# Attention pipeline lags and issue order, earlier value-window loads, and a separate semaphore for the output-projection weights

A Trainium2 kernel in raw Bass, reviewed for correctness before it was run.

## The reference

~~~python
import numpy as np
import jax
import jax.numpy as jnp
def _softmax(x, axis=-1):
    return jax.nn.softmax(x, axis=axis)
def _gelu(x):
    return jax.nn.gelu(x, approximate=True)
def _silu(x):
    return jax.nn.silu(x)
def _sigmoid(x):
    return jax.nn.sigmoid(x)
def _layernorm(x, axis=-1, eps=1e-05):
    m = jnp.mean(x, axis=axis, keepdims=True)
    v = jnp.var(x, axis=axis, keepdims=True)
    return (x - m) / jnp.sqrt(v + eps)
def _scatter_add(tgt, idx, src, axis=0):
    return tgt.at[idx].add(src)
def _segment_sum(src, seg, n):
    return jax.ops.segment_sum(src, seg, n)
kernel_name = 'mk_seq_preln_d1_jaxref_r8_751520'
def setup_inputs(seed: int=0):
    np.random.seed(seed)
    _w = jnp.asarray
    def _L0_attn_setup():
        import jax, jax.numpy as jnp
        import numpy as np
        import math
        D = 128
        H = 16
        KVH = 4
        HD = D // H
        W = 32
        N = 64
        DTR = 64
        SE = 512
        CD = D // 8
        B = 1
        L = 256
        def _forward(x, ln_g, ln_b, w_xproj, w_dt, b_dt, A_log, D_ssm, w_ssm_out, wq, wk, wv, wo, rel_bias, w_wm, b_wm, episodic, w_dc1, b_dc1, w_dc2, b_dc2, w_imp, b_imp, w_conv, b_conv):
            Bq, Lq, Dq = x.shape
            rw = jnp.asarray([0.2, 0.45, 0.15, 0.2], x.dtype)
            mu = x.mean(-1, keepdims=True)
            var = ((x - mu) ** 2).mean(-1, keepdims=True)
            xn = (x - mu) * jax.lax.rsqrt(var + 1e-05) * ln_g + ln_b
            xp = xn @ w_xproj
            dt_in, Bs, Cs = (xp[..., :DTR], xp[..., DTR:DTR + N], xp[..., DTR + N:])
            delta = jax.nn.softplus(dt_in @ w_dt + b_dt)
            A = -jnp.exp(A_log)
            def step(h, t):
                dt, bt, ct, xt = t
                h = jnp.exp(dt[:, :, None] * A) * h + (dt * xt)[:, :, None] * bt[:, None, :]
                return (h, jnp.einsum('bdn,bn->bd', h, ct))
            h0 = jnp.zeros((Bq, Dq, N), x.dtype)
            _, ysT = jax.lax.scan(step, h0, (delta.transpose(1, 0, 2), Bs.transpose(1, 0, 2), Cs.transpose(1, 0, 2), xn.transpose(1, 0, 2)))
            ssm_out = (ysT.transpose(1, 0, 2) + x * D_ssm) @ w_ssm_out
            q = (x @ wq).reshape(Bq, Lq, H, HD).transpose(0, 2, 1, 3)
            k = (x @ wk).reshape(Bq, Lq, KVH, HD).transpose(0, 2, 1, 3)
            v = (x @ wv).reshape(Bq, Lq, KVH, HD).transpose(0, 2, 1, 3)
            rep = H // KVH
            k = jnp.repeat(k, rep, axis=1)
            v = jnp.repeat(v, rep, axis=1)
            nb = Lq // W
            qb = q.reshape(Bq, H, nb, W, HD)
            kp = jnp.pad(k, ((0, 0), (0, 0), (W, W), (0, 0))).reshape(Bq, H, nb + 2, W, HD)
            vp = jnp.pad(v, ((0, 0), (0, 0), (W, W), (0, 0))).reshape(Bq, H, nb + 2, W, HD)
            k3 = jnp.concatenate([kp[:, :, i:i + nb] for i in range(3)], axis=3)
            v3 = jnp.concatenate([vp[:, :, i:i + nb] for i in range(3)], axis=3)
            scores = jnp.einsum('bhnqd,bhnkd->bhnqk', qb, k3) / math.sqrt(HD)
            qi = jnp.arange(W)
            kj = jnp.arange(3 * W)
            rel = kj[None, :] - W - qi[:, None]
            win_mask = jnp.abs(rel) <= W
            kglob = (jnp.arange(nb)[:, None] - 1) * W + kj[None, :]
            pad_mask = (kglob >= 0) & (kglob < Lq)
            bias = rel_bias[jnp.clip(rel + W, 0, 2 * W)].transpose(2, 0, 1)
            scores = scores + bias[None, :, None, :, :]
            mask = win_mask[None, :, :] & pad_mask[:, None, :]
            scores = jnp.where(mask[None, None], scores, jnp.asarray(-1000000000.0, scores.dtype))
            attn = jax.nn.softmax(scores, axis=-1)
            ao = jnp.einsum('bhnqk,bhnkd->bhnqd', attn, v3)
            ao = ao.reshape(Bq, H, Lq, HD).transpose(0, 2, 1, 3).reshape(Bq, Lq, Dq)
            attn_out = ao @ wo
            kernel = w_conv.T[:, None, :]
            xc = jax.lax.conv_general_dilated(x, kernel, (1,), [(3, 0)], dimension_numbers=('NWC', 'WIO', 'NWC'), feature_group_count=Dq)
            conv_out = jax.nn.silu(xc + b_conv)
            wm = x @ w_wm + b_wm
            dec = jax.nn.gelu(episodic @ w_dc1 + b_dc1, approximate=False) @ w_dc2 + b_dc2
            es = jnp.einsum('bld,sd->bls', x, dec[0]) / math.sqrt(Dq)
            eo = jax.nn.softmax(es, axis=-1) @ dec[0]
            mem_out = wm + 0.3 * eo
            return x + rw[0] * attn_out + rw[1] * ssm_out + rw[2] * conv_out + rw[3] * mem_out
        key = jax.random.key(seed)
        ks = jax.random.split(key, 20)
        def rn(k, shape, s=0.02):
            return jax.random.normal(k, shape, jnp.float32) * s
        return dict(x=jax.random.normal(ks[0], (B, L, D), jnp.float32), ln_g=jnp.ones((D,), jnp.float32), ln_b=jnp.zeros((D,), jnp.float32), w_xproj=rn(ks[1], (D, DTR + 2 * N)), w_dt=rn(ks[2], (DTR, D)), b_dt=jnp.zeros((D,), jnp.float32), A_log=jnp.log(jnp.tile(jnp.arange(1, N + 1, dtype=jnp.float32), (D, 1))), D_ssm=jnp.ones((D,), jnp.float32), w_ssm_out=rn(ks[3], (D, D)), wq=rn(ks[4], (D, D)), wk=rn(ks[5], (D, KVH * HD)), wv=rn(ks[6], (D, KVH * HD)), wo=rn(ks[7], (D, D)), rel_bias=rn(ks[8], (2 * W + 1, H), 0.01), w_wm=rn(ks[9], (D, D)), b_wm=jnp.zeros((D,), jnp.float32), episodic=rn(ks[10], (1, SE, CD)), w_dc1=rn(ks[11], (CD, D // 2)), b_dc1=jnp.zeros((D // 2,), jnp.float32), w_dc2=rn(ks[12], (D // 2, D)), b_dc2=jnp.zeros((D,), jnp.float32), w_imp=rn(ks[13], (D, 1)), b_imp=jnp.zeros((1,), jnp.float32), w_conv=rn(ks[14], (D, 4), 0.1), b_conv=jnp.zeros((D,), jnp.float32))
    _L0_attn_in = _L0_attn_setup()
    def _L0_ffn_setup():
        import jax, jax.numpy as jnp
        import numpy as np
        INT4_QMAX = 7.0
        def simulate_quantize_int4(w):
            scale = jnp.max(jnp.abs(w)) / INT4_QMAX
            q = jnp.clip(jnp.round(w / scale), -8.0, 7.0)
            return q * scale
        key = jax.random.key(seed)
        k_x, k_w, k_bias, k_a, k_b = jax.random.split(key, 5)
        d_in, features, rank = (128, 128, 16)
        x = jax.random.normal(k_x, (4, 1024, d_in), dtype=jnp.float32)
        kernel = jax.random.normal(k_w, (d_in, features), dtype=jnp.float32)
        bias = jax.random.normal(k_bias, (features,), dtype=jnp.float32)
        a = jax.random.normal(k_a, (d_in, rank), dtype=jnp.float32) * (1.0 / np.sqrt(d_in))
        b = jax.random.normal(k_b, (rank, features), dtype=jnp.float32) * 0.01
        return {'x': x, 'kernel': kernel, 'bias': bias, 'a': a, 'b': b}
    _L0_ffn_in = _L0_ffn_setup()
    _d = {'L0_attn_x': _L0_attn_in['x'], 'L0_attn_ln_g': _L0_attn_in['ln_g'], 'L0_attn_ln_b': _L0_attn_in['ln_b'], 'L0_attn_w_xproj': _L0_attn_in['w_xproj'], 'L0_attn_w_dt': _L0_attn_in['w_dt'], 'L0_attn_b_dt': _L0_attn_in['b_dt'], 'L0_attn_A_log': _L0_attn_in['A_log'], 'L0_attn_D_ssm': _L0_attn_in['D_ssm'], 'L0_attn_w_ssm_out': _L0_attn_in['w_ssm_out'], 'L0_attn_wq': _L0_attn_in['wq'], 'L0_attn_wk': _L0_attn_in['wk'], 'L0_attn_wv': _L0_attn_in['wv'], 'L0_attn_wo': _L0_attn_in['wo'], 'L0_attn_rel_bias': _L0_attn_in['rel_bias'], 'L0_attn_w_wm': _L0_attn_in['w_wm'], 'L0_attn_b_wm': _L0_attn_in['b_wm'], 'L0_attn_episodic': _L0_attn_in['episodic'], 'L0_attn_w_dc1': _L0_attn_in['w_dc1'], 'L0_attn_b_dc1': _L0_attn_in['b_dc1'], 'L0_attn_w_dc2': _L0_attn_in['w_dc2'], 'L0_attn_b_dc2': _L0_attn_in['b_dc2'], 'L0_attn_w_imp': _L0_attn_in['w_imp'], 'L0_attn_b_imp': _L0_attn_in['b_imp'], 'L0_attn_w_conv': _L0_attn_in['w_conv'], 'L0_attn_b_conv': _L0_attn_in['b_conv'], 'L0_ffn_kernel': _L0_ffn_in['kernel'], 'L0_ffn_bias': _L0_ffn_in['bias'], 'L0_ffn_a': _L0_ffn_in['a'], 'L0_ffn_b': _L0_ffn_in['b']}
    _x0 = _d['L0_attn_x']
    _d['L0_attn_x'] = jax.random.normal(jax.random.fold_in(jax.random.key(seed), 1), (8, 512, 128), dtype=_x0.dtype)
    del _x0
    return _d
def reference(L0_attn_x, L0_attn_ln_g, L0_attn_ln_b, L0_attn_w_xproj, L0_attn_w_dt, L0_attn_b_dt, L0_attn_A_log, L0_attn_D_ssm, L0_attn_w_ssm_out, L0_attn_wq, L0_attn_wk, L0_attn_wv, L0_attn_wo, L0_attn_rel_bias, L0_attn_w_wm, L0_attn_b_wm, L0_attn_episodic, L0_attn_w_dc1, L0_attn_b_dc1, L0_attn_w_dc2, L0_attn_b_dc2, L0_attn_w_imp, L0_attn_b_imp, L0_attn_w_conv, L0_attn_b_conv, L0_ffn_kernel, L0_ffn_bias, L0_ffn_a, L0_ffn_b):
    def _L0_attn_ref(x, ln_g, ln_b, w_xproj, w_dt, b_dt, A_log, D_ssm, w_ssm_out, wq, wk, wv, wo, rel_bias, w_wm, b_wm, episodic, w_dc1, b_dc1, w_dc2, b_dc2, w_imp, b_imp, w_conv, b_conv):
        import jax, jax.numpy as jnp
        import numpy as np
        import math
        D = 128
        H = 16
        KVH = 4
        HD = D // H
        W = 32
        N = 64
        DTR = 64
        SE = 512
        CD = D // 8
        B = 1
        L = 256
        def _forward(x, ln_g, ln_b, w_xproj, w_dt, b_dt, A_log, D_ssm, w_ssm_out, wq, wk, wv, wo, rel_bias, w_wm, b_wm, episodic, w_dc1, b_dc1, w_dc2, b_dc2, w_imp, b_imp, w_conv, b_conv):
            Bq, Lq, Dq = x.shape
            rw = jnp.asarray([0.2, 0.45, 0.15, 0.2], x.dtype)
            mu = x.mean(-1, keepdims=True)
            var = ((x - mu) ** 2).mean(-1, keepdims=True)
            xn = (x - mu) * jax.lax.rsqrt(var + 1e-05) * ln_g + ln_b
            xp = xn @ w_xproj
            dt_in, Bs, Cs = (xp[..., :DTR], xp[..., DTR:DTR + N], xp[..., DTR + N:])
            delta = jax.nn.softplus(dt_in @ w_dt + b_dt)
            A = -jnp.exp(A_log)
            def step(h, t):
                dt, bt, ct, xt = t
                h = jnp.exp(dt[:, :, None] * A) * h + (dt * xt)[:, :, None] * bt[:, None, :]
                return (h, jnp.einsum('bdn,bn->bd', h, ct))
            h0 = jnp.zeros((Bq, Dq, N), x.dtype)
            _, ysT = jax.lax.scan(step, h0, (delta.transpose(1, 0, 2), Bs.transpose(1, 0, 2), Cs.transpose(1, 0, 2), xn.transpose(1, 0, 2)))
            ssm_out = (ysT.transpose(1, 0, 2) + x * D_ssm) @ w_ssm_out
            q = (x @ wq).reshape(Bq, Lq, H, HD).transpose(0, 2, 1, 3)
            k = (x @ wk).reshape(Bq, Lq, KVH, HD).transpose(0, 2, 1, 3)
            v = (x @ wv).reshape(Bq, Lq, KVH, HD).transpose(0, 2, 1, 3)
            rep = H // KVH
            k = jnp.repeat(k, rep, axis=1)
            v = jnp.repeat(v, rep, axis=1)
            nb = Lq // W
            qb = q.reshape(Bq, H, nb, W, HD)
            kp = jnp.pad(k, ((0, 0), (0, 0), (W, W), (0, 0))).reshape(Bq, H, nb + 2, W, HD)
            vp = jnp.pad(v, ((0, 0), (0, 0), (W, W), (0, 0))).reshape(Bq, H, nb + 2, W, HD)
            k3 = jnp.concatenate([kp[:, :, i:i + nb] for i in range(3)], axis=3)
            v3 = jnp.concatenate([vp[:, :, i:i + nb] for i in range(3)], axis=3)
            scores = jnp.einsum('bhnqd,bhnkd->bhnqk', qb, k3) / math.sqrt(HD)
            qi = jnp.arange(W)
            kj = jnp.arange(3 * W)
            rel = kj[None, :] - W - qi[:, None]
            win_mask = jnp.abs(rel) <= W
            kglob = (jnp.arange(nb)[:, None] - 1) * W + kj[None, :]
            pad_mask = (kglob >= 0) & (kglob < Lq)
            bias = rel_bias[jnp.clip(rel + W, 0, 2 * W)].transpose(2, 0, 1)
            scores = scores + bias[None, :, None, :, :]
            mask = win_mask[None, :, :] & pad_mask[:, None, :]
            scores = jnp.where(mask[None, None], scores, jnp.asarray(-1000000000.0, scores.dtype))
            attn = jax.nn.softmax(scores, axis=-1)
            ao = jnp.einsum('bhnqk,bhnkd->bhnqd', attn, v3)
            ao = ao.reshape(Bq, H, Lq, HD).transpose(0, 2, 1, 3).reshape(Bq, Lq, Dq)
            attn_out = ao @ wo
            kernel = w_conv.T[:, None, :]
            xc = jax.lax.conv_general_dilated(x, kernel, (1,), [(3, 0)], dimension_numbers=('NWC', 'WIO', 'NWC'), feature_group_count=Dq)
            conv_out = jax.nn.silu(xc + b_conv)
            wm = x @ w_wm + b_wm
            dec = jax.nn.gelu(episodic @ w_dc1 + b_dc1, approximate=False) @ w_dc2 + b_dc2
            es = jnp.einsum('bld,sd->bls', x, dec[0]) / math.sqrt(Dq)
            eo = jax.nn.softmax(es, axis=-1) @ dec[0]
            mem_out = wm + 0.3 * eo
            return x + rw[0] * attn_out + rw[1] * ssm_out + rw[2] * conv_out + rw[3] * mem_out
        return _forward(x, ln_g, ln_b, w_xproj, w_dt, b_dt, A_log, D_ssm, w_ssm_out, wq, wk, wv, wo, rel_bias, w_wm, b_wm, episodic, w_dc1, b_dc1, w_dc2, b_dc2, w_imp, b_imp, w_conv, b_conv)
    def _L0_ffn_ref(x, kernel, bias, a, b):
        import jax, jax.numpy as jnp
        import numpy as np
        INT4_QMAX = 7.0
        def simulate_quantize_int4(w):
            scale = jnp.max(jnp.abs(w)) / INT4_QMAX
            q = jnp.clip(jnp.round(w / scale), -8.0, 7.0)
            return q * scale
        w = simulate_quantize_int4(kernel)
        y = jnp.einsum('bsd,df->bsf', x, w) + bias
        lora = jnp.einsum('bsr,rf->bsf', jnp.einsum('bsd,dr->bsr', x, a), b)
        return y + lora
    x = L0_attn_x
    x = x + _L0_attn_ref(_layernorm(x, axis=-1), L0_attn_ln_g, L0_attn_ln_b, L0_attn_w_xproj, L0_attn_w_dt, L0_attn_b_dt, L0_attn_A_log, L0_attn_D_ssm, L0_attn_w_ssm_out, L0_attn_wq, L0_attn_wk, L0_attn_wv, L0_attn_wo, L0_attn_rel_bias, L0_attn_w_wm, L0_attn_b_wm, L0_attn_episodic, L0_attn_w_dc1, L0_attn_b_dc1, L0_attn_w_dc2, L0_attn_b_dc2, L0_attn_w_imp, L0_attn_b_imp, L0_attn_w_conv, L0_attn_b_conv)
    x = x + _L0_ffn_ref(_layernorm(x, axis=-1), L0_ffn_kernel, L0_ffn_bias, L0_ffn_a, L0_ffn_b)
    return x
_drawn_inputs = setup_inputs
def setup_inputs(seed=0):
    import zlib
    import numpy as np
    out = dict(_drawn_inputs(seed))
    spreads = {'L0_attn_ln_g': (1.0, 0.6),
     'L0_attn_ln_b': (0.0, 0.8),
     'L0_attn_b_dt': (0.0, 0.8),
     'L0_attn_D_ssm': (1.0, 0.6),
     'L0_attn_b_wm': (0.0, 0.723),
     'L0_attn_b_dc1': (0.0, 2.0),
     'L0_attn_b_dc2': (0.0, 2.0),
     'L0_attn_b_conv': (0.0, 2.0)}
    factors = {'L0_attn_w_xproj': 3.333,
     'L0_attn_w_dt': 8.0,
     'L0_attn_A_log': 8.0,
     'L0_attn_wq': 8.0,
     'L0_attn_wk': 8.0,
     'L0_attn_wv': 8.0,
     'L0_attn_wo': 8.0,
     'L0_attn_rel_bias': 64.0,
     'L0_attn_episodic': 64.0,
     'L0_attn_w_dc1': 64.0,
     'L0_attn_w_dc2': 22.906,
     'L0_attn_w_conv': 7.839,
     'L0_ffn_a': 8.0,
     'L0_ffn_b': 8.0,
     'L0_attn_w_wm': 3.52}
    for name, (base, spread) in spreads.items():
        noise = np.random.default_rng([zlib.crc32(name.encode()), seed]).standard_normal(out[name].shape)
        drawn = base * np.exp(spread * noise) if base else spread * noise
        out[name] = jnp.asarray(drawn.astype(out[name].dtype))
    for name, factor in factors.items():
        out[name] = (out[name] * factor).astype(out[name].dtype)
    return out
~~~

## The kernel before

This version passed the check below.

Parts that the change does not touch are left out, as marked.

~~~python
from contextlib import ExitStack
import concourse.bass as bass
from concourse import mybir
F32 = mybir.dt.float32
BF16 = mybir.dt.bfloat16
ALU = mybir.AluOpType
ACT = mybir.ActivationFunctionType
AX = mybir.AxisListType
NB = 8
L = 512
D = 128
NT = L // 128
H, KVH, HD = 16, 4, 8
REP = H // KVH
W = 32
NBLK = L // W
HALO = W
LP = L + 2 * HALO
NS = 64
DTR = 64
SE = 512
CD = 16
TAPS = 4
RANK = 16
EPS = 1e-5
MASKED = -1.0e9
BIG = 3.0e38
UNITS = D // 2
PAIRS = UNITS // 2
GROUPS = UNITS // 4
RW_ATTN, RW_SSM, RW_CONV, RW_MEM, MEM_MIX = 0.2, 0.45, 0.15, 0.2, 0.3
ROUND = 12582912.0
RELPAD = 160
PRE = {n: i for i, n in enumerate(["xaT", "xnT", "dtpre", "v", "B", "C", "q", "k"])}
MEM = {n: i for i, n in enumerate(["es0", "pt0", "conv", "es1", "es2", "pt1", "es3", "pt2", "pt3"])}
TAIL = {n: i for i, n in enumerate(["proj", "back", "zT", "ffn"])}
N_PRE, N_MEM, N_TAIL = len(PRE), len(MEM), len(TAIL)
JOB_AT = {13: ("t", "back"), 15: ("p", "xaT"), 17: ("p", "xnT"), 19: ("p", "dtpre"), 21: ("p", "v"),
          23: ("t", "zT"), 26: ("t", "ffn"), 30: ("m", "es0"), 34: ("p", "B"), 35: ("p", "C"), 37: ("m", "pt0"),
          40: ("m", "conv"), 43: ("m", "es1"), 47: ("m", "es2"), 51: ("m", "pt1"), 53: ("m", "es3"),
          57: ("m", "pt2"), 59: ("m", "pt3"), 60: ("p", "q"), 62: ("p", "k")}
EMPTY_LAG = 0
LAST_PROJECT = {60: (0, 1), 61: (2, 3), 62: (4, 5)}
JOB_SLOT = {name: s for s, (_, name) in JOB_AT.items()}
AT = {
    "reduce": 3, "y_copy": 5, "project": 1, "proj_copy": 12, "residual": 14, "aggr2": 16, "root2": 17,
    "normalise2": 20, "ffn": 25, "output": 29,
    "ln_stats": 0, "ln_aggr": 2, "ln_root": 4, "ln_apply": 11, "scale_xn": 12, "softplus_exp": 20,
    "softplus_logs": 21, "lost": 22, "log1p": 23, "dt": 24, "u": 25, "high": 28, "r": 30,
    "mid": 33, "lo": 35,
    "tanh": 40, "gate": 42,
}
SETUP_AT = 5
ROWS_AT = {"store": 15, "rows": 14}
VALUE_DMA_AT = {3: (0, 1, 2, 3, 4, 5), 4: (6, 7, 8), 5: (9, 10, 11)}
PART_DMA_AT = {16: 0, 18: 1, 20: 2}
M_MAX_LAG, M_EXP_LAG, M_INV_LAG, M_DIAG_LAG = 2, 3, 4, 5
SCORES_AT = {6 + 3 * k: k for k in range(NBLK)}
BIAS_LAG, EXP_LAG, INV_LAG, PT_LAG, PT_COPY_LAG, PV_LAG, RAW_COPY_LAG, TURN_LAG, NORM_LAG = 2, (3, 4), 8, 6, 6, 8, 8, 10, 11
TURN_AHEAD = 3
AHEAD = 2
def block_at(s, lag):
    return SCORES_AT.get(s - lag)
def memory_tile_at(s, lag):
    fam, name = JOB_AT.get(s - lag, ("", ""))
    return int(name[2]) if name[:2] == "es" else None
LN = {n: i + 1 for i, n in enumerate(
    ["stats", "aggr", "ve", "nm", "r", "nb", "vr", "vrr", "ve2", "r2", "xa", "xn"])}
N_LN = len(LN)
SLOTS = 4
U_SLOTS = 2
POOL_Q = 3
UNIT_PAIRS = UNITS // 2
N_PARTS_DMA = 9
SP = {n: i + 1 for i, n in enumerate(
    ["abs", "relu", "exp", "sum", "less", "ln", "lost", "log1p", "dt", "u", "hi", "r", "mid", "lo"])}
N_SP = len(SP)
CV = {n: i + 1 for i, n in enumerate(["v", "tanh", "cs"])}
N_CV = len(CV)
L2 = {n: i + 1 for i, n in enumerate(["x1", "stats", "aggr", "ve", "nm", "r", "nb", "z"])}
N_L2 = len(L2)
N_PROJ = 3 + 4 + REP
N_V_DMA = 12
def hybrid_block_kernel(nc, x, ln_g, ln_b, w_xproj, w_dt, b_dt, A_log, D_ssm, w_ssm_out, wq, wk, wv,
# ... lines 85 to 87 left out
    with ctx:
        def sb(name, shape, dt=F32):
            return ctx.enter_context(nc.sbuf_tensor(name, shape, dt))
        def sem(name):
            return ctx.enter_context(nc.semaphore(name))
        bank = [ctx.enter_context(nc.psum_tensor(f"bank{i}", [128, 512], F32)) for i in range(8)]
# ... lines 94 to 162 left out
        dt_rows = nc.dram_tensor("dt_rows", [2, D, L], F32, kind="Internal").ap()
        decay = sb("decay", [128, POOL_Q, L])
        wide = [sb(f"wide{c}", [128, 2, L]) for c in range(SLOTS)]
        u_rows = nc.dram_tensor("u_rows", [2, 32, L], F32, kind="Internal").ap()
# ... lines 167 to 169 left out
        v_tok = sb("v_tok", [128, NT, KVH, HD])
        q4 = sb("q4", [128, NBLK, REP, W])
        k4 = sb("k4", [128, KVH, LP])
        vw = sb("vw", [3 * W, NBLK, KVH, HD])
        hst = sb("hst", [128, 8, L])
        prod = sb("prod", [128, 8, L])
# ... lines 176 to 182 left out
        ao_raw = sb("ao_raw", [128, 2, 128])
        ao_q = sb("ao_q", [128, NBLK, KVH * HD])
        aoT = sb("aoT", [128, 4, REP, W])
        mmx = sb("mmx", [128, NT])
# ... lines 187 to 199 left out
        vz = sb("vz", [128, NT])
        rz = sb("rz", [128, NT])
        nmz = sb("nmz", [128, NT])
        nbz = sb("nbz", [128, NT])
        zT, z = fT, outb
        x_in = [sem(f"x_in{i}") for i in range(2)]
        w_first, w_in = sem("w_first"), sem("w_in")
        a_in = sem("a_in")
        rel_out, bias_in = sem("rel_out"), sem("bias_in")
        bias_done = sem("bias_done")
        pool_zeros = sem("pool_zeros")
        w_scaled = sem("w_scaled")
        const_ready = sem("const_ready")
        pt_clean = sem("pt_clean")
        init = sem("init")
        u_ready = sem("u_ready")
        exp_done, dbx_done, scan_done = sem("exp_done"), sem("dbx_done"), sem("scan_done")
        prod_done, red_done, y_evac = sem("prod_done"), sem("red_done"), sem("y_evac")
        s_ready, s_max = sem("s_ready"), sem("s_max")
        p_exp, p_inv = sem("p_exp"), sem("p_inv")
        pt_ready, pt_evac, pv_ready, raw_evac = sem("pt_ready"), sem("pt_evac"), sem("pv_ready"), sem("raw_evac")
        turned, ao_norm, heads_ready, heads_evac = sem("turned"), sem("ao_norm"), sem("heads_ready"), sem("heads_evac")
        wo_clean = sem("wo_clean")
        ready = {f: sem(f"{f}_job_ready") for f in "pmt"}
        done = {f: sem(f"{f}_job_done") for f in "pmt"}
        ln_step, sp_step, cv_step, l2_step = sem("ln_step"), sem("sp_step"), sem("cv_step"), sem("l2_step")
        parts_in, v_in = sem("parts_in"), sem("v_in")
        rows_out = sem("rows_out")
        wide_in = [sem(f"wide_in{c}") for c in range(SLOTS)]
        urows_out, gbx_done = sem("urows_out"), sem("gbx_done")
        uwide_in = [sem(f"uwide_in{c}") for c in range(U_SLOTS)]
        head_tables = sem("head_tables")
        delta_weight = sem("delta_weight")
        m_max, m_exp, m_inv, m_diag = sem("m_max"), sem("m_exp"), sem("m_inv"), sem("m_diag")
        out_ready, out_done = sem("out_ready"), sem("out_done")
        COUNT = {"p": N_PRE, "m": N_MEM, "t": N_TAIL}
        INDEX = {"p": PRE, "m": MEM, "t": TAIL}
        def wait(eng, s, value):
            if isinstance(value, int) and value <= 0:
                return
            eng.wait_ge(s, value)
        def job_count(fam, B, name):
            return B * COUNT[fam] + INDEX[fam][name] + 1
        def column(v):
            return v.rearrange("(p a) -> p a", a=1)
# ... lines 245 to 260 left out
        INIT = {n: i + 1 for i, n in enumerate(
# ... lines 262 to 265 left out
        N_FIRST_DMA, N_W_DMA, N_WO_DMA = 13, 14, 16
# ... lines 267 to 291 left out
        def _(sp):
# ... lines 293 to 333 left out
            def body(B, p):
                for m in range(UNIT_PAIRS):
# ... lines 336 to 344 left out
                    if m == ROWS_AT["store"] and not first(B):
                        store(B - 1, 1 - p)
                    if m in VALUE_DMA_AT and not first(B):
                        window_values(B, VALUE_DMA_AT[m])
                    if not last(B):
                        if m == ROWS_AT["rows"]:
                            store_rows(B + 1, 1 - p)
                        if m in PART_DMA_AT:
                            spread_parts(sp, B + 1, 1 - p, PART_DMA_AT[m])
            def load_weights():
                n = 0
                for dst, src in ((bconv_col, column(b_conv)), (bwm_col, column(b_wm)), (bdc2_col, column(b_dc2)),
                                 (wconv_s[:, :], w_conv),
                                 (epi[:, :, :], episodic[0].rearrange("(c p) k -> p c k", p=128)),
                                 (w_dc1_s[:, :], w_dc1), (bdc1_col[:, :], column(b_dc1)), (w_dc2_s[:, :], w_dc2),
                                 (wf[:, :], ffn_w), (fa[:, :], ffn_a), (fb[:, :], ffn_b),
                                 (bias_row[:, :], ffn_bias.rearrange("(a n) -> a n", a=1)),
                                 (w_ssm[:, :], w_ssm_out), (w_x[:, :], w_wm)):
                    sp.dma_start(dst, src).then_inc(w_in, 16)
                    n += 1
                assert n == N_W_DMA
            def load_output_weights():
                sp.wait_ge(wo_clean, 1)
                for c in range(4):
                    for g in range(KVH):
                        sp.dma_start(wo4[32 * c + g * HD:32 * c + g * HD + HD, c, :, :],
                                     wo[g * REP * HD:(g + 1) * REP * HD, :].rearrange("(r h) e -> h r e", r=REP)) \
                            .then_inc(w_in, 16)
            def window_values(B, which):
                wait(sp, done["p"], job_count("p", B, "v"))
                if first(B):
                    sp.wait_ge(const_ready, 3)
                else:
                    wait(sp, u_ready, B * POOL_Q * GROUPS + 3)
                for j, m in (divmod(n, 4) for n in which):
                    blocks = [n for n in range(NBLK) if 0 <= n - 1 + j < NBLK and (n - 1 + j) % 4 == m]
                    t0 = (blocks[0] - 1 + j) // 4
                    sp.dma_start(vw[32 * j:32 * j + 32, blocks[0]:blocks[-1] + 1:4, :, :]
                                 .rearrange("p n g h -> p n (g h)"),
                                 v_tok[32 * m:32 * m + 32, t0:t0 + len(blocks), :, :]
                                 .rearrange("p t g h -> p t (g h)")).then_inc(v_in, 16)
            def bias_out():
                sp.wait_ge(init, INIT["rel_c"])
                sp.dma_start(rel_dram, relpad[:, :].unsqueeze(1).to_broadcast([H, W, RELPAD])).then_inc(rel_out, 16)
            def bias_back():
                sp.wait_ge(rel_out, 16)
                flat = rel_dram.rearrange("h q k -> (h q k)")
                for r in range(REP):
                    src = bass.AP(flat.tensor, flat.offset + r * W * RELPAD + W,
                                  [[RELPAD - 1, W], [REP * W * RELPAD, KVH], [1, 3 * W]])
                    sp.dma_start(bias3[r * W:(r + 1) * W, 1, :, :], src).then_inc(bias_in, 16)
            def front(B, p):
# ... lines 397 to 404 left out
                for m in range(U_SLOTS):
                    widen_u(B, p, m)
                for at in VALUE_DMA_AT.values():
                    window_values(B, at)
                load_output_weights()
            def store(B, p):
                wait(sp, out_ready, B + 1)
                dst = out[B] if isinstance(B, int) else out[bass.ds(B, 1)].rearrange("a l d -> (a l) d")
                sp.dma_start(dst.rearrange("(t p) d -> p t d", p=128), outb[:, :, :]).then_inc(out_done, 16)
            run_batches(sp, front, body, store)
            sp.wait_ge(out_done, 16 * NB + 1)
        @block.scalar
        def _(act):
            def decay_rates():
                act.wait_ge(init, INIT["rel_t"])
                for j in range(2):
                    ins = nc.scalar.activation(A_rep[64 * j:64 * j + 64, :],
                                               bank[2][64 * j:64 * j + 64, 0:D].rearrange("p (g j) -> p g j", j=2)[:, :, j],
                                               ACT.Exp)
                ins.then_inc(init, 1)
                act.wait_ge(init, INIT["A_e"])
                nc.scalar.activation(A_rep[:, :], A_rep[:, :], ACT.Copy, scale=-1.0).then_inc(init, 1)
                nc.scalar.activation(relpad[:, W:W + 2 * W + 1], bank[3][0:H, 0:2 * W + 1], ACT.Copy,
                                     scale=-1.0).then_inc(init, 1)
            def setup_step(s):
                if s == 0:
                    act.wait_ge(w_in, 16 * (N_W_DMA + N_WO_DMA))
                    act.wait_ge(init, INIT["epi_t"])
                    nc.scalar.activation(epiT, jobP[0:CD, :], ACT.Copy).then_inc(init, 1)
                if s == 1:
                    act.wait_ge(init, INIT["hid"])
                    nc.scalar.activation(hidT, jobP[0:64, :], ACT.Gelu, bias=bdc1_col[:, :]).then_inc(init, 1)
                if s == 2:
                    act.wait_ge(init, INIT["dec"])
                    nc.scalar.activation(decT, jobP[:, :], ACT.Identity, bias=bdc2_col).then_inc(init, 1)
                    act.wait_ge(init, INIT["dec_c"])
                    nc.scalar.activation(decTs[:, :], decT, ACT.Copy, scale=float(D) ** -0.5).then_inc(init, 1)
                if s == 3:
                    act.wait_ge(init, INIT["dec_t"])
                    nc.scalar.activation(dec_m[:, :, :].rearrange("p c d -> p (c d)"), jobP[:, :], ACT.Copy,
                                         scale=RW_MEM * MEM_MIX).then_inc(init, 1)
                    nc.scalar.activation(wf_abs[:, :], wf[:, :], ACT.Abs).then_inc(init, 1)
                if s == 5:
                    act.wait_ge(init, INIT["w_bc"])
                    nc.scalar.activation(wsc[:, 0:1], jobP[:, 0:1], ACT.Copy).then_inc(init, 1)
                if s == 6:
                    act.wait_ge(init, INIT["fa_t"])
                    nc.scalar.activation(faT[:, :], jobP[0:RANK, 0:D], ACT.Copy).then_inc(init, 1)
            def ln_apply(B):
# ... lines 454 to 563 left out
            def probabilities(B, k, half):
                if half == 0:
                    wait(act, s_max, B * NBLK + k + 1)
                    wait(act, pt_ready, B * NBLK + k - 1)
                    wait(act, p_inv, B * NBLK + k - 3)
                for g in (2 * half, 2 * half + 1):
                    ins = nc.scalar.activation(prob[:, k % 2, g, :], s_sb[:, k % 2, g, :], ACT.Exp,
# ... lines 571 to 574 left out
            def probT_copy(B, k):
                wait(act, pt_ready, B * NBLK + k + 1)
                wait(act, pv_ready, B * NBLK + k)
                nc.scalar.activation(probT[:, :, :].rearrange("p g t -> p (g t)"), ptP[0:3 * W, :], ACT.Copy) \
                    .then_inc(pt_evac, 1)
            def raw_copy(B, k):
                wait(act, pv_ready, B * NBLK + k + 1)
                wait(act, turned, B * NBLK + k - 1)
                nc.scalar.activation(ao_raw[:, k % 2, :], ptP[:, 0:128], ACT.Copy).then_inc(raw_evac, 1)
            def heads_copy(B):
# ... lines 585 to 629 left out
            def body(B, p):
                for s in range(UNITS):
# ... lines 632 to 646 left out
                    for half in range(2):
                        k = block_at(s, EXP_LAG[half])
                        if k is not None:
                            probabilities(B, k, half)
                    k = block_at(s, PT_COPY_LAG)
                    if k is not None:
                        probT_copy(B, k)
                    k = block_at(s, RAW_COPY_LAG)
                    if k is not None:
                        raw_copy(B, k)
                    t = memory_tile_at(s, M_EXP_LAG)
                    if t is not None:
                        mem_exp(B, t)
                    t = memory_tile_at(s, M_DIAG_LAG)
                    if t is not None:
                        mem_diag(B, t)
                    if s - EMPTY_LAG in JOB_AT:
# ... lines 664 to 683 left out
                heads_copy(B)
                y_copy(B)
                proj_copy(B)
                normalise2(B)
                zT_copy(B)
            run_batches(act, front, body, tail)
        @block.tensor
        def _(pe):
            mm = nc.tensor.matmul
            def transposes(srcs, rows, step, job=jobP):
                for c, src in enumerate(srcs):
                    ins = nc.tensor.transpose(job[0:rows, c * step:(c + 1) * step], src, ident[:, :])
                return ins
            pe.sem_inc(heads_ready, 1)
            pe.wait_ge(const_ready, 1)
            pe.wait_ge(a_in, 16 * 3)
            nc.tensor.transpose(bank[2][:, 0:D], alog2[:, :, :].rearrange("p j n -> p (j n)"), ident[:, :]).then_inc(init, 1)
            nc.tensor.transpose(bank[3][0:H, 0:2 * W + 1], rel_raw[:, :], ident[0:2 * W + 1, 0:2 * W + 1]).then_inc(init, 1)
            pe.wait_ge(w_first, 16 * N_FIRST_DMA)
            nc.tensor.transpose(bank[0][0:DTR, 0:D], w_dti[:, :], ident[:, :]).then_inc(delta_weight, 1)
            def setup_step(s):
                if s == 0:
                    pe.wait_ge(w_in, 16 * (N_W_DMA + N_WO_DMA))
                    wait(pe, done["p"], job_count("p", 0, "v"))
                    transposes([epi[:, c, :] for c in range(4)], CD, 128).then_inc(init, 1)
                if s == 1:
                    pe.wait_ge(init, INIT["epi_c"])
                    mm(jobP[0:64, :], w_dc1_s[:, :], epiT, start=True, stop=True).then_inc(init, 1)
                if s == 2:
                    pe.wait_ge(init, INIT["gelu"])
                    mm(jobP[:, :], w_dc2_s[:, :], hidT, start=True, stop=True).then_inc(init, 1)
                if s == 3:
                    pe.wait_ge(init, INIT["dec_s"])
                    transposes([decT[:, c * 128:(c + 1) * 128] for c in range(4)], 128, 128).then_inc(init, 1)
                if s == 4:
                    pe.wait_ge(init, INIT["w_max"])
                    nc.tensor.transpose(jobP[0:1, 0:D], wmax[:, :], ident[:, :]).then_inc(init, 1)
                if s == 5:
                    pe.wait_ge(init, INIT["w_max1"])
                    mm(jobP[:, 0:1], ones_row[:, :], wmax1[:, :], start=True, stop=True).then_inc(init, 1)
                if s == 6:
                    pe.wait_ge(init, INIT["w_q3"])
                    nc.tensor.transpose(jobP[0:RANK, 0:D], fa[:, :], ident[:, :]).then_inc(init, 1)
                if s == 7:
                    pe.wait_ge(init, INIT["fa_c"])
                    mm(jobP[:, 0:D], faT[:, :], fb[:, :], start=True, stop=True).then_inc(init, 1)
                if s == 8:
                    pe.wait_ge(init, INIT["W2"])
                    pe.wait_ge(w_scaled, 4)
            before = [None]
            def fill(fam, B, name):
                if before[0] is not None:
                    f, b, n = before[0]
                    wait(pe, done[f], job_count(f, b, n))
            def filled(ins, fam, B, name):
                ins.then_inc(ready[fam], 1)
                before[0] = (fam, B, name)
            def pre_job(name, B, p, front=False):
                job = job_bank(front, name)
                if not front:
                    fill("p", B, name)
                elif PRE[name] >= 4:
                    pe.wait_ge(done["p"], PRE[name] - 3)
                if name == "xaT":
                    wait(pe, ln_step, B * N_LN + LN["xa"])
                    ins = transposes([xa[:, t, :] for t in range(NT)], 128, 128, job)
                elif name == "xnT":
                    wait(pe, ln_step, B * N_LN + LN["xn"])
                    ins = transposes([xn[:, t, :] for t in range(NT)], 128, 128, job)
                elif name == "dtpre":
                    wait(pe, done["p"], job_count("p", B, "xnT"))
                    ins = mm(job[:, :], w_delta[:, :], xnT[:, :], start=True, stop=True)
# ... lines 756 to 799 left out
            def scores(B, p, k):
                if k == 0:
                    wait(pe, done["p"], job_count("p", B, "k"))
                wait(pe, s_max, B * NBLK + k)
                wait(pe, ao_norm, B * NBLK + max(0, k - TURN_AHEAD))
                mm(sP[:, 0:KVH * 3 * W], q4[:, k, :, :].rearrange("p r q -> p (r q)"), k4[:, :, k * W:k * W + 3 * W],
                   start=True, stop=True).then_inc(s_ready, 1)
            def prob_transposes(B, k):
                wait(pe, p_exp, B * NBLK + k + 1)
                wait(pe, raw_evac, B * NBLK + k)
                if k == 0:
                    wait(pe, heads_evac, B)
# ... lines 812 to 814 left out
            def values(B, p, k):
                if k == 0:
                    wait(pe, v_in, (B + 1) * 16 * N_V_DMA)
                wait(pe, pt_evac, B * NBLK + k + 1)
                for g in range(KVH):
                    ins = mm(ptP[32 * g:32 * g + HD, 0:128], vw[:, k, g, :], probT[:, g, :], start=True, stop=True)
                ins.then_inc(pv_ready, 1)
            def turn(B, k):
                wait(pe, raw_evac, B * NBLK + k + 1)
                wait(pe, ao_norm, B * NBLK + k)
                nc.tensor.transpose(sP[:, KVH * 3 * W:], ao_raw[:, k % 2, :], ident[:, :]).then_inc(turned, 1)
            def heads(B):
                wait(pe, ao_norm, (B + 1) * NBLK)
                transposes([ao_q[:, 4 * a:4 * a + 4, :].rearrange("p k c -> p (k c)") for a in range(4)], 128, 128, ptP) \
                    .then_inc(heads_ready, 1)
# ... lines 830 to 889 left out
                else:
                    ins = ffn_half(1)
                filled(ins, "t", B, name)
            def body(B, p):
                before[0] = ("p", B, "k")
                for s in range(UNITS):
                    if s + AHEAD < UNITS:
                        unit_u(B, p, s + AHEAD)
                    elif not last(B):
                        unit_u(B + 1, 1 - p, s + AHEAD - UNITS)
                    if first(B):
                        setup_step(s - SETUP_AT)
                    else:
                        if s == AT["reduce"]:
                            reduce_group(B - 1, GROUPS - 1)
                        if 0 <= s - AT["project"] < N_PROJ:
                            project(B - 1, 1 - p, s - AT["project"])
                    if s >= AT["reduce"] + 4 and (s - AT["reduce"]) % 4 == 0:
                        reduce_group(B, (s - AT["reduce"]) // 4 - 1)
                    k = block_at(s, 0)
                    if k is not None:
                        scores(B, p, k)
                    k = block_at(s, PT_LAG)
                    if k is not None:
                        prob_transposes(B, k)
                    k = block_at(s, PV_LAG)
                    if k is not None:
                        values(B, p, k)
                    k = block_at(s, TURN_LAG)
                    if k is not None:
                        turn(B, k)
                    if s == UNITS - 1:
                        heads(B)
                    for tap in range(TAPS):
                        if s == JOB_SLOT["conv"] - 1 + tap // 2:
                            conv_tap(B, p, tap)
                    fam, name = JOB_AT.get(s, ("", ""))
                    if s == AT["ffn"] and not first(B):
                        ffn_begin(B - 1)
                    if fam == "t" and not first(B):
                        tail_job(name, B - 1, 1 - p)
                    if fam == "p" and not last(B):
                        pre_job(name, B + 1, 1 - p)
                    if fam == "m" and name != "conv":
                        mem_job(name, B, p)
                    if last(B):
                        for n in LAST_PROJECT.get(s, ()):
                            project(B, p, n)
            def tail(B, p):
                for n in range(6, N_PROJ - 1):
                    project(B, p, n)
                reduce_group(B, GROUPS - 1)
                project(B, p, N_PROJ - 1)
# ... lines 943 to 948 left out
        def _(dve):
            v = nc.vector
            dve.sem_inc(out_done, 1)
            def first_tables():
                dve.wait_ge(const_ready, 1)
                dve.wait_ge(w_first, 16 * N_FIRST_DMA)
                dve.wait_ge(delta_weight, 1)
                v.tensor_scalar(w_dtiT[:, :], bank[0][0:DTR, 0:D], 1.0, None, ALU.mult).then_inc(delta_weight, 1)
                v.tensor_reduce(q_mask[:, :], ident[:, :].rearrange("p (g r h) -> p r g h", g=KVH, r=REP), AX.XY,
                                ALU.add).then_inc(head_tables, 1)
                v.tensor_scalar(wk_rep[:, :].rearrange("p (g r h) -> p g r h", g=KVH, r=REP),
                                wk_s[:, :].rearrange("p (g h) -> p g h", g=KVH).unsqueeze(2)
                                .to_broadcast([D, KVH, REP, HD]), 1.0, None, ALU.mult).then_inc(head_tables, 1)
                dve.wait_ge(head_tables, 1)
                v.tensor_scalar(q_mask[:, :], q_mask[:, :], -float(HD) ** -0.5, None, ALU.mult).then_inc(head_tables, 1)
                dve.wait_ge(delta_weight, 3)
                v.tensor_scalar(w_delta[:, :], bank[1][:, 0:D], 1.0, None, ALU.mult).then_inc(delta_weight, 1)
            def finish_bias():
                dve.wait_ge(bias_in, 16 * REP)
                for row in (0, 2):
                    v.tensor_scalar(bias3[:, row, :, W * (row == 0):3 * W - W * (row == 2)],
                                    bias3[:, 1, :, W * (row == 0):3 * W - W * (row == 2)], 1.0, None, ALU.mult)
                v.memset(bias3[:, 0, :, 0:W], -MASKED)
                v.memset(bias3[:, 2, :, 2 * W:3 * W], -MASKED).then_inc(bias_done, 1)
            def setup_step(s):
                if s == 1:
                    dve.wait_ge(w_in, 16 * (N_W_DMA + N_WO_DMA))
                    v.tensor_scalar(w_ssm[:, :], w_ssm[:, :], RW_SSM, None, ALU.mult).then_inc(w_scaled, 1)
                    v.scalar_tensor_tensor(w_x[:, :], w_x[:, :], RW_MEM, ident[:, :], ALU.mult, ALU.add).then_inc(w_scaled, 1)
                    v.tensor_scalar(cs_id[:, :], ident[:, :], 0.5 * RW_CONV, None, ALU.mult)
                    v.tensor_scalar(bwm_s[:, :], bwm_col, RW_MEM, None, ALU.mult)
                    for k in range(TAPS):
                        ins = v.tensor_scalar(convdiag[:, k, :], ident[:, :], wconv_s[:, k:k + 1], None, ALU.mult)
                    ins.then_inc(w_scaled, 1)
                    dve.wait_ge(w_scaled, 2)
                    v.scalar_tensor_tensor(w_x[:, :], w_ssm[:, :], dssm_col, w_x[:, :], ALU.mult, ALU.add).then_inc(w_scaled, 1)
                if s == 3:
                    dve.wait_ge(init, INIT["w_abs"])
                    v.tensor_reduce(wmax[:, :], wf_abs[:, :], AX.X, ALU.max).then_inc(init, 1)
                if s == 4:
                    dve.wait_ge(init, INIT["w_maxt"])
                    v.tensor_reduce(wmax1[:, :], jobP[0:1, 0:D], AX.X, ALU.max).then_inc(init, 1)
                if s == 5:
                    dve.wait_ge(init, INIT["w_c"])
                    v.reciprocal(wsc[:, 3:4], wsc[:, 0:1]).then_inc(init, 1)
                    dve.wait_ge(init, INIT["w_r"])
                    v.tensor_scalar(wsc[:, 1:2], wsc[:, 3:4], 7.0, None, ALU.mult)
                    v.tensor_scalar(wsc[:, 2:3], wsc[:, 0:1], 1.0 / 7.0, None, ALU.mult).then_inc(init, 1)
                    dve.wait_ge(init, INIT["w_s"])
                    v.tensor_scalar(wf_abs[:, :], wf[:, :], wsc[:, 1:2], ROUND, ALU.mult, ALU.add).then_inc(init, 1)
# ... lines 999 to 1018 left out
            def front(B, p):
                v.memset(wo4[:, :, :, :], 0.0).then_inc(wo_clean, 1)
                v.memset(ptP[:, :], 0.0).then_inc(pt_clean, 1)
                ln_stats(B)
# ... lines 1023 to 1030 left out
                if s == 0:
                    wait(dve, done["p"], job_count("p", B, "C"))
                i, q = divmod(s, 4)
                if q == POOL_Q:
                    return
                wait(dve, u_ready, B * POOL_Q * GROUPS + POOL_Q * i + q + 1)
                v.tensor_tensor(uP[s % 4][:, :], uP[s % 4][:, :], B2[p][:, :], ALU.mult).then_inc(dbx_done, 1)
            def unit_scan(B, s):
                wait(dve, exp_done, B * UNITS + s + 1)
                i, q = divmod(s, 4)
                if q == POOL_Q:
                    wait(dve, gbx_done, B * GROUPS + i + 1)
                    kept, into = uP[q][:, :], uwide[(i // 2) % U_SLOTS][:, i % 2, :]
                else:
                    wait(dve, dbx_done, B * POOL_Q * GROUPS + POOL_Q * i + q + 1)
                    kept, into = decay[:, q, :], uP[q]
                wait(dve, prod_done, B * PAIRS + s // 2 - 3)
                v.tensor_tensor_scan(hst[:, s % 8, :], kept, into[:, :], 0.0, ALU.mult,
                                     ALU.add).then_inc(scan_done, 1)
            def scores_there(B, k):
                wait(dve, s_ready, B * NBLK + k + 1)
                wait(dve, p_exp, B * NBLK + k - 1)
                if k >= TURN_AHEAD:
                    wait(dve, turned, B * NBLK + k - TURN_AHEAD + 1)
            def bias_and_max(B, k):
                row = 0 if k == 0 else 2 if k == NBLK - 1 else 1
                for g in range(KVH):
                    ins = v.tensor_tensor_reduce(s_sb[:, k % 2, g, :], sP[:, g * 3 * W:(g + 1) * 3 * W],
                                                 bias3[:, row, g, :], 1.0, BIG, ALU.add, ALU.min,
                                                 nmax[:, k % 2, g:g + 1])
                ins.then_inc(s_max, 1)
            def inverse_sums(B, k):
                wait(dve, p_exp, B * NBLK + k + 1)
                v.reciprocal(pinv[:, k % 4, :], psum_r[:, k % 4, :]).then_inc(p_inv, 1)
            def output_norm(B, k):
                wait(dve, turned, B * NBLK + k + 1)
                wait(dve, p_inv, B * NBLK + k + 1)
                wait(dve, heads_ready, B)
                v.tensor_tensor(ao_q[:, k, :].rearrange("p (g h) -> p g h", h=HD),
                                sP[:, KVH * 3 * W:].rearrange("p (g c) -> p g c", c=W)[:, :, 0:HD],
                                pinv[:, k % 4, :].unsqueeze(2).to_broadcast([128, KVH, HD]), ALU.mult).then_inc(ao_norm, 1)
            def mem_max(B, t):
                wait_job(dve, "m", B, f"es{t}")
                v.tensor_reduce(mmx[:, t:t + 1], jobP[:, :], AX.X, ALU.max, negate=True).then_inc(m_max, 1)
            def mem_inv(B, t):
                wait(dve, m_exp, B * NT + t + 1)
# ... lines 1077 to 1104 left out
            def body(B, p):
                for s in range(UNITS):
                    if s == AT["ln_aggr"] and not last(B):
                        ln_stats_there(B + 1)
                    k = block_at(s, BIAS_LAG)
                    if k is not None:
                        scores_there(B, k)
                    if s == AT["aggr2"] and not first(B):
# ... lines 1113 to 1116 left out
                    if first(B):
# ... lines 1118 to 1121 left out
                        setup_step(s - SETUP_AT)
                    k = block_at(s, BIAS_LAG)
                    if k is not None:
                        bias_and_max(B, k)
                    k = block_at(s, INV_LAG)
                    if k is not None:
                        inverse_sums(B, k)
                    k = block_at(s, NORM_LAG)
                    if k is not None:
                        output_norm(B, k)
                    t = memory_tile_at(s, M_MAX_LAG)
                    if t is not None:
                        mem_max(B, t)
                    t = memory_tile_at(s, M_INV_LAG)
                    if t is not None:
                        mem_inv(B, t)
                    if s == AT["gate"]:
# ... lines 1139 to 1159 left out
        def _(pool):
# ... lines 1161 to 1169 left out
            def other_constants():
# ... lines 1171 to 1177 left out
                g.memset(ones_row[:, :], 1.0).then_inc(pool_zeros, 1)
                turn = 2
                pool.wait_ge(pool_zeros, turn)
                for part in range(3):
                    rows = sel_bc[32 * part:32 * part + 32, :, :, :]
                    g.affine_select(out=rows, in_=rows, compare_op=ALU.not_equal, fill=1.0, base=0,
                                    pattern=[[-2, GROUPS], [-1, 2], [0, NS]], channel_multiplier=1) \
                        .then_inc(pool_zeros, 1)
                    turn += 1
                    pool.wait_ge(pool_zeros, turn)
                for j in range(2):
                    rows = sel_red[64 * j:64 * j + 64, :, :]
                    ins = g.affine_select(out=rows, in_=rows, compare_op=ALU.not_equal, fill=1.0, base=-j,
                                          pattern=[[-2, GROUPS], [1, 32]], channel_multiplier=0)
                    if j == 0:
                        ins.then_inc(pool_zeros, 1)
                        turn += 1
                        pool.wait_ge(pool_zeros, turn)
                ins.then_inc(const_ready, 1)
            def ln_root_step(B, n):
# ... lines 1198 to 1252 left out
_INS = ["L0_attn_x", "L0_attn_ln_g", "L0_attn_ln_b", "L0_attn_w_xproj", "L0_attn_w_dt", "L0_attn_b_dt",
# ... lines 1254 to 1257 left out
def kernel(**inputs):
# ... lines 1259 to 1264 left out
    for name in _INS:
        a = _np.ascontiguousarray(inputs[name])
        arrays[f"in_{name}_dram"] = a
        args.append(nc.dram_tensor(f"in_{name}_dram", a.shape, _mybir.dt.from_np(a.dtype), kind="ExternalInput").ap())
    rel_dram = nc.dram_tensor("rel_table", [H, W, RELPAD], F32, kind="Internal").ap()
    out = nc.dram_tensor("out_0_dram", (NB, L, D), F32, kind="ExternalOutput").ap()
# ... lines 1271 to 1274 left out
~~~

## The change

The change shortens the windowed-attention pipeline by one slot. The transpose of the raw heads is issued with lag 9, ahead of the probability transposes, and the normalisation follows at lag 10, so the vector engine's explicit wait on `turned` before the score reduction is dropped. The value-window DMAs are issued two steps earlier in each batch. The output-projection weights get their own semaphore `wo_in`, so setup no longer stalls on 16 small DMAs whose data is first needed after the first batch.

~~~diff
--- before.py
+++ after.py
@@ -51,13 +51,13 @@
     "tanh": 40, "gate": 42,
 }
 SETUP_AT = 5
 ROWS_AT = {"store": 15, "rows": 14}
-VALUE_DMA_AT = {3: (0, 1, 2, 3, 4, 5), 4: (6, 7, 8), 5: (9, 10, 11)}
+VALUE_DMA_AT = {1: (0, 1, 2, 3, 4, 5), 2: (6, 7, 8), 3: (9, 10, 11)}
 PART_DMA_AT = {16: 0, 18: 1, 20: 2}
 M_MAX_LAG, M_EXP_LAG, M_INV_LAG, M_DIAG_LAG = 2, 3, 4, 5
 SCORES_AT = {6 + 3 * k: k for k in range(NBLK)}
-BIAS_LAG, EXP_LAG, INV_LAG, PT_LAG, PT_COPY_LAG, PV_LAG, RAW_COPY_LAG, TURN_LAG, NORM_LAG = 2, (3, 4), 8, 6, 6, 8, 8, 10, 11
+BIAS_LAG, EXP_LAG, INV_LAG, PT_LAG, PT_COPY_LAG, PV_LAG, RAW_COPY_LAG, TURN_LAG, NORM_LAG = 2, (3, 4), 8, 6, 6, 8, 8, 9, 10
 TURN_AHEAD = 3
 AHEAD = 2
 def block_at(s, lag):
     return SCORES_AT.get(s - lag)
@@ -218,9 +218,9 @@
         s_ready, s_max = sem("s_ready"), sem("s_max")
         p_exp, p_inv = sem("p_exp"), sem("p_inv")
         pt_ready, pt_evac, pv_ready, raw_evac = sem("pt_ready"), sem("pt_evac"), sem("pv_ready"), sem("raw_evac")
         turned, ao_norm, heads_ready, heads_evac = sem("turned"), sem("ao_norm"), sem("heads_ready"), sem("heads_evac")
-        wo_clean = sem("wo_clean")
+        wo_clean, wo_in = sem("wo_clean"), sem("wo_in")
         ready = {f: sem(f"{f}_job_ready") for f in "pmt"}
         done = {f: sem(f"{f}_job_done") for f in "pmt"}
         ln_step, sp_step, cv_step, l2_step = sem("ln_step"), sem("sp_step"), sem("cv_step"), sem("l2_step")
         parts_in, v_in = sem("parts_in"), sem("v_in")
@@ -368,9 +368,9 @@
                 for c in range(4):
                     for g in range(KVH):
                         sp.dma_start(wo4[32 * c + g * HD:32 * c + g * HD + HD, c, :, :],
                                      wo[g * REP * HD:(g + 1) * REP * HD, :].rearrange("(r h) e -> h r e", r=REP)) \
-                            .then_inc(w_in, 16)
+                            .then_inc(wo_in, 16)
             def window_values(B, which):
                 wait(sp, done["p"], job_count("p", B, "v"))
                 if first(B):
                     sp.wait_ge(const_ready, 3)
@@ -427,9 +427,9 @@
                 nc.scalar.activation(relpad[:, W:W + 2 * W + 1], bank[3][0:H, 0:2 * W + 1], ACT.Copy,
                                      scale=-1.0).then_inc(init, 1)
             def setup_step(s):
                 if s == 0:
-                    act.wait_ge(w_in, 16 * (N_W_DMA + N_WO_DMA))
+                    act.wait_ge(w_in, 16 * N_W_DMA)
                     act.wait_ge(init, INIT["epi_t"])
                     nc.scalar.activation(epiT, jobP[0:CD, :], ACT.Copy).then_inc(init, 1)
                 if s == 1:
                     act.wait_ge(init, INIT["hid"])
@@ -702,9 +702,9 @@
             pe.wait_ge(w_first, 16 * N_FIRST_DMA)
             nc.tensor.transpose(bank[0][0:DTR, 0:D], w_dti[:, :], ident[:, :]).then_inc(delta_weight, 1)
             def setup_step(s):
                 if s == 0:
-                    pe.wait_ge(w_in, 16 * (N_W_DMA + N_WO_DMA))
+                    pe.wait_ge(w_in, 16 * N_W_DMA)
                     wait(pe, done["p"], job_count("p", 0, "v"))
                     transposes([epi[:, c, :] for c in range(4)], CD, 128).then_inc(init, 1)
                 if s == 1:
                     pe.wait_ge(init, INIT["epi_c"])
@@ -729,8 +729,9 @@
                     mm(jobP[:, 0:D], faT[:, :], fb[:, :], start=True, stop=True).then_inc(init, 1)
                 if s == 8:
                     pe.wait_ge(init, INIT["W2"])
                     pe.wait_ge(w_scaled, 4)
+                    pe.wait_ge(wo_in, 16 * N_WO_DMA)
             before = [None]
             def fill(fam, B, name):
                 if before[0] is not None:
                     f, b, n = before[0]
@@ -908,17 +909,17 @@
                         reduce_group(B, (s - AT["reduce"]) // 4 - 1)
                     k = block_at(s, 0)
                     if k is not None:
                         scores(B, p, k)
+                    k = block_at(s, TURN_LAG)
+                    if k is not None:
+                        turn(B, k)
                     k = block_at(s, PT_LAG)
                     if k is not None:
                         prob_transposes(B, k)
                     k = block_at(s, PV_LAG)
                     if k is not None:
                         values(B, p, k)
-                    k = block_at(s, TURN_LAG)
-                    if k is not None:
-                        turn(B, k)
                     if s == UNITS - 1:
                         heads(B)
                     for tap in range(TAPS):
                         if s == JOB_SLOT["conv"] - 1 + tap // 2:
@@ -971,9 +972,9 @@
                 v.memset(bias3[:, 0, :, 0:W], -MASKED)
                 v.memset(bias3[:, 2, :, 2 * W:3 * W], -MASKED).then_inc(bias_done, 1)
             def setup_step(s):
                 if s == 1:
-                    dve.wait_ge(w_in, 16 * (N_W_DMA + N_WO_DMA))
+                    dve.wait_ge(w_in, 16 * N_W_DMA)
                     v.tensor_scalar(w_ssm[:, :], w_ssm[:, :], RW_SSM, None, ALU.mult).then_inc(w_scaled, 1)
                     v.scalar_tensor_tensor(w_x[:, :], w_x[:, :], RW_MEM, ident[:, :], ALU.mult, ALU.add).then_inc(w_scaled, 1)
                     v.tensor_scalar(cs_id[:, :], ident[:, :], 0.5 * RW_CONV, None, ALU.mult)
                     v.tensor_scalar(bwm_s[:, :], bwm_col, RW_MEM, None, ALU.mult)
@@ -1049,10 +1050,8 @@
                                      ALU.add).then_inc(scan_done, 1)
             def scores_there(B, k):
                 wait(dve, s_ready, B * NBLK + k + 1)
                 wait(dve, p_exp, B * NBLK + k - 1)
-                if k >= TURN_AHEAD:
-                    wait(dve, turned, B * NBLK + k - TURN_AHEAD + 1)
             def bias_and_max(B, k):
                 row = 0 if k == 0 else 2 if k == NBLK - 1 else 1
                 for g in range(KVH):
                     ins = v.tensor_tensor_reduce(s_sb[:, k % 2, g, :], sP[:, g * 3 * W:(g + 1) * 3 * W],
~~~

## The check

The check is the build for the chip, then a run in the instruction-level simulator with its race detector on. The run must end, and the outputs must be finite and agree with the reference within bounds. The ways it can end:

A. it passes
B. a data race: two accesses to the same memory (SBUF, PSUM or DRAM) that nothing orders, a PSUM bank conflict among them
C. a semaphore race: a wait that different increments can meet, or an increment or clear that is not ordered with a wait and can change what the wait sees
D. deadlock or hang: instructions wait on each other for ever, whether the build finds the cycle, the simulator stops, or the run times out
E. NaN or inf turns up in an output or on the way
F. wrong values: finite, but they differ from the reference by more than the check allows
G. a read of memory that was never written or still holds another tile's data, or an access out of bounds
H. the build refuses the kernel: no space, an operand or instruction that the hardware rules do not allow, or a check of the builder such as low-precision accumulation
I. the chip stops the program with an error

## The review, before the run

**Weights semaphore.** `load_weights` issues 14 DMAs, so `w_in >= 16 * N_W_DMA` covers them all, and no visible code still adds to `w_in` beyond that. The 16 `wo4` DMAs now raise `wo_in`. PE waits for 256 at setup step 8 (slot 13 of the first batch), before any projection. The memset of `wo4` is ordered by `wo_clean`. No cycle arises, because SP reaches these DMAs in its front. The old wait also implied `const_ready >= 3`. PE presumably takes that itself for `sel_bc`, but those lines are not shown.

**Value windows.** `vw` is last read by `values(B-1, 15)` at slot 59. The DMA still waits for `u_ready >= B*48 + 3`, which is PE's `unit_u(B, 2)` at slot 0, later in PE order. `done["p"]` covers `v_tok`. The count stays 12 per batch. At step 1 nothing SP waits on needs a later SP step. Safe.

**`ao_raw` and `ptP`.** `raw_copy(k)` waits for `turn(k-2)`. `turn(k)` and `prob_transposes(k+1)` both wait for `raw_copy(k)`, and `output_norm(k-1)`, for which `turn(k)` also waits, does not need `prob_transposes(k+1)`, so swapping them adds no cycle. `pinv` is written at lag 8 and read at lag 10, with a `p_inv` wait.

**Bank `sP`.** PE writes scores to columns 0:384 and turned heads to 384:512. DVE reads both parts. They share one bank over all 128 partitions. The Trainium skill's PSUM page says a TensorE write and a VectorE access to the same bank and quadrant collide even at disjoint columns, so every such pair needs an order.

Steady state, after the change:
- `scores(k+3)` and `turn(k)` share slot 3k+15, in that PE order.
- DVE does `output_norm(k)` at 3k+16 and `bias_and_max(k+3)` at 3k+17.
- The removed wait is covered: `output_norm(k)` waits for `turned >= k+1` and precedes `bias_and_max(k+3)` on DVE.
- `turn(k+1)` against `bias_and_max(k+3)`: PE first issues `scores(k+4)`, whose `wait(pe, s_max, B * NBLK + k)` requires that reduction. Safe while `scores(k+4)` exists.

The end of the batch has no `scores(16)`. Take `turn(13)`:
- `scores(15)` and `turn(12)` are at PE slot 51, and `turn(13)` is at slot 54.
- `bias_and_max(15)` is at DVE slot 53. It reads `sP[:, 0:384]` and raises `s_max` to 16B+16.
- `turn(13)` waits for `ao_norm >= 16B+13`, given by `output_norm(12)`. That now sits at slot 52, **before** `bias_and_max(15)`.
- Its other wait, `raw_evac >= 16B+14`, leads through `raw_copy(13)`, `values(13)`, `probT_copy(13)` and `probabilities(13)`. On ACT the latest score wait before it is for `probabilities(14)`, `s_max >= 16B+15`. `probabilities(15)` comes at ACT slots 54 and 55.
- `es3` at PE slot 53 waits only for the previous job to be emptied.
- `unit_u(56)` at PE slot 54 should need the scan of unit 52 to free `uP[0]`, normally DVE slot 53.

No visible wait makes PE see `s_max` 16 before `turn(13)` writes the bank. In the old version NORM_LAG 11 put `output_norm(12)` in slot 53, after `bias_and_max(15)` in the body. The `ao_norm` wait of `turn(13)` therefore carried this order implicitly. Moving the norm one slot earlier loses it.

`turn(14)` and `turn(15)` wait for `output_norm(13)` and `(14)`, at slots 55 and 58, so they are safe. The next batch's `scores(0)` waits for all 16 of both `s_max` and `ao_norm`.

The least trusted place is `turn(B, 13)` against `bias_and_max(B, 15)`, in every batch. It would be saved only if hidden DVE code ran the scan of unit 52 after that reduction. The numbers themselves would stay right in a simple simulation, since the columns are disjoint.

A 17%, B 73%, C 2%, D 4%, E 0.5%, F 1.5%, G 1%, H 0.5%, I 0.5%.

Forecast: B.

## The result

The version failed with a data race.

~~~text
PsumBankConflict: PSUM bank conflict (core 0): PE WRITE(bank5) and the earlier DVE READ(bank5) both use PSUM bank 5, partitions 0-31, and nothing orders them: the earlier instruction is DVE instruction #305 and engine PE is only synchronized with DVE instructions through #298. Two engines may not access one 2048-byte PSUM bank within the same 32-partition quadrant at the same time, reads included and whether or not their bytes overlap (here partitions 0-127 on DVE and 0-127 on PE): the bank is one single-ported RAM per partition and the hardware does not arbitrate. On trn2 the NEFF runs to completion and NRT reports TRAINIUM_NC_ERROR_TYPE_PSUM_COLLISION (NRT_EXEC_COMPLETED_WITH_ERR, code 1004), a colliding read can return corrupted data and a colliding Activation or DVE write is mostly dropped; measured for every pairing of a PE write, an Activation read or write and a DVE read or write in one block, clean across quadrants and across banks. Order the two with a semaphore wait, or put them on different banks. (neuron-cc's scheduler fences such pairs, in a pass concourse does not run; Tile serializes the accesses to each PSUM bank.)
Prior Instruction I-6813 : DVE TENSOR_TENSOR_REDUCE_ADD_MIN out=[dt.float32@s_sb_set+672:[[768, 128], [1, 96]], dt.float32@nmax_set+7:[[8, 128], [1, 1]]] in=[dt.float32@bank5_set+288:[[512, 128], [1, 96]], dt.float32@bias3_set+1056:[[1152, 128], [1, 96]], 300000000000000000000000000000000000000, 1] isa_opcode=174 verify=True op_name=TENSOR_TENSOR_REDUCE_ADD_MIN rd1_en=True subdim=0 shape=CustomDveShape.TTSS imm2=0.0 row=1 perf_max=0 stateful=False 
Current Instruction I-3940 :  PE Matmult wait:S[ao_norm]>=13 out=[dt.float32@bank5_set+384:[[512, 128], [1, 128]]] in=[dt.float32@ident_set:[[128, 128], [1, 128]], dt.float32@ao_raw_set+128:[[256, 128], [1, 128]]] start_tensor_calc=True stop_tensor_calc=True is_transpose=True tile_size=(128, 128) tile_position=(0, 0)  update:S[turned]++1
~~~

## The repair

A later version passed the same check. Against the failing version:

~~~diff
--- before.py
+++ after.py
@@ -817,18 +817,20 @@
                 if k == 0:
                     wait(pe, v_in, (B + 1) * 16 * N_V_DMA)
                 wait(pe, pt_evac, B * NBLK + k + 1)
                 for g in range(KVH):
                     ins = mm(ptP[32 * g:32 * g + HD, 0:128], vw[:, k, g, :], probT[:, g, :], start=True, stop=True)
                 ins.then_inc(pv_ready, 1)
             def turn(B, k):
                 wait(pe, raw_evac, B * NBLK + k + 1)
                 wait(pe, ao_norm, B * NBLK + k)
+                if k + TURN_AHEAD >= NBLK:
+                    wait(pe, s_max, (B + 1) * NBLK)
                 nc.tensor.transpose(sP[:, KVH * 3 * W:], ao_raw[:, k % 2, :], ident[:, :]).then_inc(turned, 1)
             def heads(B):
                 wait(pe, ao_norm, (B + 1) * NBLK)
                 transposes([ao_q[:, 4 * a:4 * a + 4, :].rearrange("p k c -> p (k c)") for a in range(4)], 128, 128, ptP) \
                     .then_inc(heads_ready, 1)
             def conv_tap(B, p, tap):
                 if tap == 0:
                     fill("m", B, "conv")
                 o = HALO - (TAPS - 1) + tap
~~~

## Why

The score reduction and the head transpose share one PSUM bank. In the tool's message, PE writes `bank5_set+384` (the turned-heads columns of `sP`) and DVE reads `bank5_set+288` (score group 3).

**Which trips**
- On the PE side, the wait is `S[ao_norm]>=13` and the source is `ao_raw_set+128`, so `k` is odd. With `wait(pe, ao_norm, B * NBLK + k)` this is `turn(0, 13)`.
- On the DVE side, `bias3_set+1056` is 2·384 + 288, so row 2, group 3. `bias_and_max` uses row 2 only for `k == NBLK - 1`. The output `s_sb_set+672` is 384 + 288, so `k` is odd. This is the last reduction of `bias_and_max(0, 15)`.

**Why nothing orders them**
- In the middle of a batch, `turn(k)` shares a PE slot with `scores(k+3)`, which is issued just before it. `scores(k+3)` waits for `s_max >= B*16 + k+3`, which `bias_and_max(k+2)` raises. So `turn(k)` comes after that read.
- The last scores, `scores(15)`, are at slot 6 + 45 = 51, beside `turn(12)`. `turn(13)` is at slot 6 + 39 + 9 = 54 with no `scores(16)` before it. It must follow `bias_and_max(15)`, which is at DVE slot 6 + 45 + 2 = 53.
- What `turn(13)` does wait for is `ao_norm >= 13`, raised by `output_norm(12)`. With `NORM_LAG` 10 that is at DVE slot 6 + 36 + 10 = 52, one slot before the reduction.
- With `NORM_LAG` 11 it stood at slot 53, after `bias_and_max(15)` in the DVE body. The same `ao_norm` wait then covered the reduction as well.

The fault is therefore the `NORM_LAG` change from 11 to 10 together with the `TURN_LAG` change from 10 to 9. Together they removed an order that no wait stated.

**The repair.** `if k + TURN_AHEAD >= NBLK: wait(pe, s_max, (B + 1) * NBLK)` applies to `k` = 13, 14 and 15. It makes `turn(13)` wait for the sixteenth `s_max` of the batch, which is raised by the last group of `bias_and_max(15)`, the very read in the message. This is a real semaphore order, so it cures the conflict.

For `k` = 14 and 15 the wait adds nothing here. `output_norm(13)` and `output_norm(14)` are at slots 55 and 58, already after the reduction.

The repair does not deadlock. On PE, `scores(15)` and `turn(12)` precede `turn(13)`. `bias_and_max(15)` needs the former, and `output_norm(12)`, before it on DVE, needs the latter.

**Parts not involved.** The `VALUE_DMA_AT` and `wo_in` changes and the dropped `turned` wait in `scores_there` are kept by the passing version. Restoring the dropped wait would not help. For `k` = 15 it asks for `turned >= 13`, which orders DVE after `turn(12)` and says nothing of PE after DVE.

**Not settled.** Nothing shows which DVE instruction #298 is. The message names one conflict, so the same pair in later batches is inferred from the code. Restoring `NORM_LAG` 11 alone is not run; by the slots it would put `output_norm(k)` after `bias_and_max(k+3)` in the DVE body, so it would no longer cover the dropped `turned` wait.

## On a chip

Yes, if the two overlap in time, which no run shows: the Trainium skill's PSUM page says a TensorE write and a VectorE read in one bank and quadrant collide even at disjoint columns, without arbitration. The NEFF then finishes with status 1004 and the read mostly returns wrong data. Here that would corrupt the scores of the last block of a batch.

## The review in hindsight

The forecast was right, and so was the place: `turn(B, 13)` against `bias_and_max(B, 15)`. The deciding step was to ask what still orders the pair once `scores(k+4)` no longer exists, and then to count slots: `output_norm(12)` at 52 against the reduction at 53. It also followed the other wait, `raw_evac`, back through ACT and found that it reaches only `probabilities(14)`, so no second path supplied the order.

It also separated the two directions correctly: the removed `turned` wait is covered by `output_norm` on the same engine, and only the PE-after-DVE direction was lost. The remaining doubt was a path through `unit_u` and the hidden DVE code that runs the scan of unit 52, both left out above. The tool's report, that PE is synchronized only through DVE #298, shows that no such path covered #305. There is no real flaw in the step that decided it.

## What to carry to other kernels

When a change moves a stage by one slot, list every wait on that stage's semaphore and ask which earlier instructions of the same engine it also covered; those orders can vanish silently. Check the last trips of a software pipeline separately, because an order carried by the next iteration's instruction is missing where there is no next iteration. For PSUM, do this per bank and quadrant, since disjoint columns of one bank still conflict. A removed wait should be judged in its own direction: reader after writer and writer after reader need separate proofs.
